# A change to a kernel

A Trainium2 kernel in Tile for eight cores. Each change is traced through the code before it is run; then its result is given, and at the end why.

## The inputs

From the reference program:

~~~python
kernel_name = 'mk_adj_resnorm_d2_adj_r2_9e34f1'
~~~

The reference program's inputs, by name, type and shape, before any split over the cores:

~~~text
x: bfloat16 [4096, 256]
adj: bfloat16 [4096, 4096]
L0_gnn_Wks: bfloat16 [8, 256, 64]
L0_gnn_Wqs: bfloat16 [8, 256, 64]
L0_gnn_Wvs: bfloat16 [8, 256, 64]
L0_gnn_Wo: bfloat16 [8, 64, 256]
L1_gnn_W_neigh: bfloat16 [256, 256]
L1_gnn_b_neigh: bfloat16 [256]
L1_gnn_W_self: bfloat16 [256, 256]
L1_gnn_b_self: bfloat16 [256]
~~~

## The kernel

This version passes the check below.

~~~python
import ml_dtypes
import numpy as np
import concourse.bass as bass
from concourse import mybir
A = mybir.AluOpType
F = mybir.ActivationFunctionType
X = mybir.AxisListType.X
BF = mybir.dt.bfloat16
F32 = mybir.dt.float32
F16 = mybir.dt.float16
U32 = mybir.dt.uint32
TA, TB = 4, 8
P = 128
NI = 4
NH = 8
NT = 32
BIG = 1.0e16
def input_shard_spec():
    return {}
def ap_of(t, offset, pattern):
    return bass.AP(t.tensor if hasattr(t, "tensor") else t, offset, pattern)
def kernel(tc, ins, outs):
    nc = tc.nc
    x, adj = ins["x"], ins["adj"]
    Wk, Wq, Wv, Wo = (ins["L0_gnn_" + n] for n in ("Wks", "Wqs", "Wvs", "Wo"))
    Wn, bn = ins["L1_gnn_W_neigh"], ins["L1_gnn_b_neigh"]
    Ws, bs = ins["L1_gnn_W_self"], ins["L1_gnn_b_self"]
    out = outs[0]
    pid = nc.sync.partition_id()
    bfn = ml_dtypes.bfloat16
    cb = np.zeros((P, 4 * P + 2), np.float32)
    cb[:, 0:P] = np.eye(P)
    kk, mm = np.meshgrid(np.arange(P), np.arange(P), indexing="ij")
    cb[:, P:2 * P] = np.where(kk < mm, 0.0, -1.0)
    cb[:, 2 * P:3 * P] = (np.arange(P) - P)[None, :]
    cb[:, 3 * P + 2:] = 1.0
    cb[:, 3 * P:3 * P + 2] = 0.0
    cb_d = nc.inline_tensor(cb.astype(bfn), name="cb_c")
    cf = np.zeros((P, P), np.float32)
    cf[:, 0:32] = (np.arange(32) % TA != 0)[None, :]
    cf[:, 32:64] = (np.arange(32) % TB != 0)[None, :]
    cf[:, 64:P] = np.concatenate([np.eye(64), np.eye(64)], 0)
    cf_d = nc.inline_tensor(cf, name="cf_c")
    xr = x[:, :].rearrange("(p i c) d -> c p i d", i=NI, c=8)
    adr = adj[:, :].rearrange("(p i c) m -> c p i m", i=NI, c=8)
    from contextlib import ExitStack
    with ExitStack() as es:
        cp = es.enter_context(tc.sbuf_pool(name="consts", bufs=1))
        wp = es.enter_context(tc.sbuf_pool(name="work", bufs=2))
        inner = es.enter_context(ExitStack())
        pp = es.enter_context(tc.psum_pool(name="ps", bufs=2))
        adjp = inner.enter_context(tc.sbuf_pool(name="adjp", bufs=1))
        ohp = inner.enter_context(tc.sbuf_pool(name="ohp", bufs=16))
        ep = inner.enter_context(tc.sbuf_pool(name="ep", bufs=4))
        b01 = cp.tile([P, 1], F32, name="b01")
        nc.vector.memset(b01[:], 0.01)
        mh5 = cp.tile([P, 1], F32, name="mh5")
        nc.vector.memset(mh5[:], -0.5)
        warm = cp.tile([P, 512], BF, name="warm")
        nc.vector.memset(warm[:], 0.0)
        tab = cp.tile([P, 1], F32, name="tab")
        nc.scalar.activation(tab[:], b01[:], F.Exp)
        aT = cp.tile([P, NI, 32, 129], F16, name="aT")
        ids = cp.tile([P, 32], F32, name="ids")
        nc.gpsimd.iota(ids[:], pattern=[[1, 32]], base=-2048, channel_multiplier=32, allow_small_or_imprecise_dtypes=True)
        for i in range(NI):
            nc.gpsimd.tensor_copy(aT[:, i, :, 64], ids[:])
        xg = cp.tile([P, NI, 12, 257], BF, name="xg")
        nc.gpsimd.memset(xg[:, :, :, 256:257], 1.0)
        def heat(n):
            for _ in range(n):
                pw = pp.tile([P, 512], F32, name="pw", tag="z3", bufs=1)
                nc.tensor.matmul(pw[:], lhsT=warm[:, 0:P], rhs=warm[:], start=True, stop=True)
        heat(12)
        ao = [adjp.tile([P, 4096], BF, name="ao", bufs=3) for i in range(NI)]
        xo = cp.tile([P, NI, 257], BF, name="xo")
        wq = cp.tile([P, 2, NH, 64], BF, name="wq")
        wk = cp.tile([P, 2, NH, 64], BF, name="wk")
        wv = cp.tile([P, 2, NH, 64], BF, name="wv")
        cbt = cp.tile([P, 4 * P + 2], BF, name="cbt")
        nc.scalar.dma_start(out=cbt[:], in_=cb_d[:, :])
        def load_w(t, w):
            for a in range(2):
                nc.scalar.dma_start(out=t[:, a], in_=w[:, a * P:(a + 1) * P, :].rearrange("h p k -> p h k"))
        def load_a(i):
            nc.sync.dma_start(out=ao[i][:], in_=adr[bass.ds(pid, 1), :, i, :].rearrange("c p m -> (c p) m"))
        load_a(0)
        load_w(wk, Wk)
        nc.sync.dma_start(out=xo[:, :, :256], in_=xr[bass.ds(pid, 1)].rearrange("c p i d -> (c p) i d"))
        load_w(wq, Wq)
        cft = cp.tile([P, P], F32, name="cft")
        nc.scalar.dma_start(out=cft[:], in_=cf_d[:, :])
        load_a(1)
        load_w(wv, Wv)
        load_a(2)
        wo = cp.tile([P, 4, 256], BF, name="wo")
        nc.scalar.dma_start(out=wo[:], in_=Wo[:, :, :].rearrange("(b t) k o -> (t k) b o", t=2))
        wn = cp.tile([P, 2, 256], BF, name="wn")
        ws = cp.tile([P, 2, 256], BF, name="ws")
        nc.scalar.dma_start(out=wn[:], in_=Wn[:, :].rearrange("(a p) d -> p a d", p=P))
        nc.scalar.dma_start(out=ws[:], in_=Ws[:, :].rearrange("(a p) d -> p a d", p=P))
        brow = cp.tile([P, 2, 256], BF, name="brow")
        nc.scalar.dma_start(out=brow[0:1, 0, :], in_=bn[None, :])
        nc.scalar.dma_start(out=brow[0:1, 1, :], in_=bs[None, :])
        load_a(3)
        dg16 = cp.tile([P, NI], BF, name="dg16")
        for i in range(NI):
            nc.sync.dma_start(out=dg16[:, i:i + 1], in_=bass.AP(adj, pid * 4097 + i * 8 * 4097, [[32 * 4097, P], [1, 1]]))
        ident, rankm, iom = cbt[:, 0:P], cbt[:, P:2 * P], cbt[:, 2 * P:3 * P]
        ones = cbt[:, 3 * P + 2:]
        nc.gpsimd.memset(xo[:, :, 256:257], 1.0)
        def copy(k, dst, src):
            (nc.scalar.copy if k else nc.vector.tensor_copy)(dst, src)
        ring = [0]
        def bank(shape, dt, wide=True):
            tags = ("m", "sc", "z0", "m", "sc", "z1", "z2", "z3") if wide else ("m",)
            ring[0] += 1
            tag = tags[ring[0] % len(tags)]
            return pp.tile(shape, dt, name="bk", tag=tag, bufs=1 if tag[0] == "z" else 2)
        def transposes(dst, srcs, k=0, wide=True):
            for j, (d, ss) in enumerate(zip(dst, srcs)):
                pt = bank([P, len(ss), P], BF, wide)
                for e, s1 in enumerate(ss):
                    nc.tensor.transpose(pt[:, e, :], s1, ident)
                copy((j + k) % 2, d, pt[:])
        wkT = cp.tile([P, 4, 256], BF, name="wkT")
        xoT = cp.tile([P, 2, NI, P], BF, name="xoT")
        qT = cp.tile([P, 4, 512], BF, name="qT")
        qp = cp.tile([P, 2, NI, 2, NH, 64], BF, name="qp")
        def head_blocks(w):
            return [[w[:, a, 2 * b:2 * b + 2, :].rearrange("p h k -> p (h k)") for a in range(2)] for b in range(4)]
        def prep_q():
            transposes([wkT[:, b].rearrange("p (a d) -> p a d", a=2) for b in range(4)], head_blocks(wk))
            transposes([xoT[:, a] for a in range(2)], [[xo[:, i, a * P:(a + 1) * P] for i in range(NI)] for a in range(2)])
            for b in range(4):
                pm = bank([P, 512], F32)
                for a in range(2):
                    nc.tensor.matmul(pm[:], lhsT=wq[:, a, 2 * b:2 * b + 2, :].rearrange("p h k -> p (h k)"),
                                     rhs=xoT[:, a].rearrange("p i q -> p (i q)"), start=(a == 0), stop=(a == 1))
                (nc.scalar.mul if b % 2 else nc.vector.tensor_scalar_mul)(qT[:, b, :], pm[:], 0.125)
            for b in range(4):
                for a in range(2):
                    pms = [bank([P, 512], F32) for h in range(2)]
                    for h in range(2):
                        r = slice(64 * h, 64 * h + 64)
                        nc.tensor.matmul(pms[h][:], lhsT=wkT[r, b, a * P:(a + 1) * P], rhs=qT[r, b, :], start=True, stop=True)
                    for h in range(2):
                        copy(h, qp[:, a, :, :, 2 * b + h, :], pms[h][:].rearrange("p (i g q) -> p i g q", i=NI, g=2))
        maskT = cp.tile([P, NI, 12, 64], BF, name="maskT")
        idx = cp.tile([P, NI, 12], U32, name="idx")
        over = cp.tile([P, NI], F32, name="over")
        selfm = cp.tile([P, NI, 64], BF, name="selfm")
        slots = cp.tile([P, NI, 64], F32, name="slots")
        idsel = cp.tile([P, 130], BF, name="idsel")
        nc.gpsimd.tensor_copy(idsel[:, 0:P], ident)
        nc.gpsimd.memset(idsel[:, P:P + 2], 0.0)
        nc.gpsimd.memset(idsel[0:64, P:P + 1], 1.0)
        nc.gpsimd.memset(idsel[64:P, P + 1:P + 2], 1.0)
        def lists_t(i, wide=False):
            v = ao[i][:].rearrange("p (m t) -> p t m", t=32)
            pres = wp.tile([P, 2, 32], BF, name="pres")
            for j, t0 in enumerate(range(0, 32, 3)):
                n = min(3, 32 - t0)
                pt = bank([P, 3, 130], F32, wide)
                for e in range(n):
                    nc.tensor.matmul(pt[:, e], lhsT=v[:, t0 + e, :], rhs=idsel[:], start=True, stop=True)
                nc.vector.tensor_scalar_min(pres[:, :, t0:t0 + n].rearrange("p g t -> p t g"), pt[:, 0:n, P:P + 2], 1.0)
                o = bass.AP(aT[:].tensor, aT[:, i, t0, 0].offset, [list(aT[:].ap[0]), [129, n], [65, 2], [1, 64]])
                copy(j % (2 if wide else 4) != 1, o, pt[:, 0:n, 0:P].rearrange("p t (g q) -> p t g q", g=2))
                yield
            incl = wp.tile([P, 64], BF, name="incl")
            pf = pres[:].rearrange("p g t -> p (g t)")
            nc.vector.tensor_tensor_scan(incl[:], cft[:, 0:64], pf, 0.0, op0=A.mult, op1=A.add)
            ps = pp.tile([P, 512], F32, name="ps", tag="m")
            nc.tensor.matmul(ps[:, 0:64], lhsT=rankm, rhs=pf, start=True, stop=False)
            nc.tensor.matmul(ps[:, 0:64], lhsT=ones, rhs=incl[:], start=False, stop=True)
            nc.vector.scalar_tensor_tensor(slots[:, i, :], pf, -128.0, ps[:, 0:64], op0=A.mult, op1=A.add)
            ov = wp.tile([P, 64], F32, name="ov")
            nc.vector.tensor_tensor_reduce(ov[:], ps[:, 0:64], pf, 1.0, 0.0, op0=A.mult, op1=A.max, accum_out=over[:, i:i + 1])
            sw = wp.tile([P, 1], F32, name="sw")
            nc.vector.tensor_scalar(sw[:], dg16[:, i:i + 1], -float(np.exp(-0.01)), 1.0, op0=A.mult, op1=A.add)
            nc.vector.tensor_scalar(selfm[:, i, :], cft[:, 64:128], sw[:], None, op0=A.mult)
            yield
        def lists_u(i):
          for n in range(3):
            pk = pp.tile([P, 4, 65], F32, name="pk", tag="m")
            for e in range(4):
                ts = [(4 * n + e) * TA + k for k in range(TA)] if n < 2 else [e * TB + k for k in range(TB)]
                for k, t in enumerate(ts):
                    col = t if n < 2 else 32 + t
                    oh = ohp.tile([P, P], BF, name="oh")
                    nc.vector.tensor_scalar(oh[:], iom, slots[:, i, col:col + 1], None, op0=A.is_equal)
                    nc.tensor.matmul(pk[:, e, :], lhsT=oh[:], rhs=aT[:, i, t, 0:65] if n < 2 else aT[:, i, t, 64:129],
                                     start=(k == 0), stop=(k == len(ts) - 1))
                    yield
            m0, i0 = (0, 64) if n < 2 else (1, 0)
            nc.vector.tensor_scalar_add(idx[:, i, 4 * n:4 * n + 4], pk[:, :, i0], 2048.0)
            nc.scalar.copy(maskT[:, i, 4 * n:4 * n + 4, :], pk[:, :, m0:m0 + 64])
            for e in range(4):
                nc.gpsimd.indirect_dma_start(out=xg[:, i, 4 * n + e, :256], out_offset=None, in_=x[:, :],
                                             in_offset=bass.IndirectOffsetOnAxis(ap=idx[:, i, 4 * n + e:4 * n + e + 1], axis=0))
        zTs = {}
        lsum = cp.tile([P, NI, 2, 4], F32, name="lsum")
        def bc(m):
            return m.unsqueeze(1).to_broadcast([P, NH, 64])
        pselfs, zs, xts = {}, {}, {}
        def qrhs(a, i, g):
            return qp[:, a, i, g].rearrange("p h q -> p (h q)")
        def attn_self(i):
            sc = pp.tile([P, 512], F32, name="sc", tag="sc")
            for a in range(2):
                for g in range(2):
                    r = slice(64 * g, 64 * g + 64)
                    nc.tensor.matmul(sc[r, :], lhsT=xoT[:, a, i, r], rhs=qrhs(a, i, g), start=(a == 0), stop=(a == 1))
            e0 = ep.tile([P, NH, 64], BF, name="e0")
            nc.scalar.activation(e0[:].rearrange("p h q -> p (h q)"), sc[:], F.Exp, bias=b01[:])
            pselfs[i] = ep.tile([P, NH, 64], BF, name="pself", bufs=2)
            nc.vector.tensor_tensor(pselfs[i][:], e0[:], bc(selfm[:, i, :]), op=A.mult)
        def fetch(i, u):
            pt = pp.tile([P, 2, P], BF, name="ptx", tag="m")
            for a in range(2):
                nc.tensor.transpose(pt[:, a, :], xg[:, i, u, a * P:(a + 1) * P], ident)
            xts[i, u] = ep.tile([P, 2, P], BF, name="xt")
            nc.scalar.copy(xts[i, u][:], pt[:])
        def zacc(z, lhs, rhs, start, stop):
            for b in range(4):
                nc.tensor.matmul(z[b][:], lhsT=lhs[:, 2 * b:2 * b + 2, :].rearrange("p h q -> p (h q)"), rhs=rhs, start=start, stop=stop)
        def attn_u(i, u):
            g = 0 if u < 8 else 1
            xt = xts.pop((i, u))
            sc = pp.tile([P, 512], F32, name="sc", tag="sc")
            for a in range(2):
                nc.tensor.matmul(sc[:], lhsT=xt[:, a, :], rhs=qrhs(a, i, g), start=(a == 0), stop=(a == 1))
            e0 = ep.tile([P, NH, 64], BF, name="e0")
            nc.scalar.activation(e0[:].rearrange("p h q -> p (h q)"), sc[:], F.Exp)
            e1 = ep.tile([P, NH, 64], BF, name="e1")
            nc.vector.tensor_tensor(e1[:], e0[:], bc(maskT[:, i, u, :]), op=A.mult)
            return e1
        def attn_z(i, u, e1):
            g = 0 if u < 8 else 1
            if u in (0, 8):
                zs[i, g] = [pp.tile([P, 257], F32, name="z%d" % b, tag="z%d" % b, bufs=1) for b in range(4)]
                r = slice(64 * g, 64 * g + 64)
                zacc(zs[i, g], pselfs[i][r], xo[r, i, :], True, False)
            zacc(zs[i, g], e1, xg[:, i, u, :], False, u in (7, 11))
            if u in (7, 11):
                finish_z(i, g)
        def finish_z(i, g):
            z = zs.pop((i, g))
            rl = wp.tile([P, 4], F32, name="rl")
            zn = ep.tile([P, 4, 256], BF, name="zn", bufs=2)
            for b in range(4):
                nc.vector.tensor_copy(lsum[:, i, g, b:b + 1], z[b][:, 256:257])
            nc.vector.reciprocal(rl[:], lsum[:, i, g, :])
            for b in range(4):
                (nc.vector.tensor_scalar_mul if b % 2 else nc.scalar.mul)(zn[:, b, :], z[b][:, :256], rl[:, b:b + 1])
            r = slice(64 * g, 64 * g + 64)
            if g == 0:
                zTs[i] = ep.tile([P, 2, NH, P], BF, name="zT", bufs=2)
            for a in range(2):
                pt = pp.tile([P, 4, P], BF, name="pt", tag="m")
                for b in range(4):
                    nc.tensor.transpose(pt[:, b, :], zn[:, b, a * P:(a + 1) * P], ident)
                copy(a, zTs[i][:, a, :, r], pt[:].rearrange("p b (h q) -> p (b h) q", h=2))
        wnT = cp.tile([P, 2, 256], BF, name="wnT")
        wsT = cp.tile([P, 2, 256], BF, name="wsT")
        def prep_n():
            for t, w in ((wnT, wn), (wsT, ws)):
                transposes([t[:, a].rearrange("p (o d) -> p o d", o=2) for a in range(2)],
                           [[w[:, o, a * P:(a + 1) * P] for o in range(2)] for a in range(2)], wide=False)
        rdeg = cp.tile([P, NI], F32, name="rdeg")
        junk = ep.tile([P, 2048], BF, name="junk", bufs=1)
        dsum = cp.tile([P, NI, 2], F32, name="dsum")
        def degree(i):
            for k in range(2):
                nc.scalar.activation(junk[:], ao[i][:, 2048 * k:2048 * k + 2048], F.Copy, accum_out=dsum[:, i, k:k + 1])
            nc.vector.scalar_tensor_tensor(rdeg[:, i:i + 1], dsum[:, i, 0:1], 1e-5, dsum[:, i, 1:2], op0=A.add, op1=A.add)
            nc.vector.reciprocal(rdeg[:, i:i + 1], rdeg[:, i:i + 1])
        def layernorm(dst, src, dst2=None):
            st = wp.tile([P, 6], F32, name="st")
            nc.vector.bn_stats(st[:], src)
            mv = wp.tile([P, 2], F32, name="mv")
            nc.vector.bn_aggr(mv[:], st[:])
            ve = wp.tile([P, 1], F32, name="ve")
            nc.vector.tensor_scalar_add(ve[:], mv[:, 1:2], 1e-5)
            rs = wp.tile([P, 1], F32, name="rs")
            nc.gpsimd.tensor_tensor(rs[:], ve[:], mh5[:], op=A.pow)
            nc.vector.tensor_scalar(dst, src, mv[:, 0:1], rs[:], op0=A.subtract, op1=A.mult)
            if dst2 is not None:
                nc.vector.tensor_scalar(dst2, src, mv[:, 0:1], rs[:], op0=A.subtract, op1=A.mult)
        mine = cp.tile([P, NI, 256], BF, name="mine")
        x1f = cp.tile([P, NI, 256], F32, name="x1f")
        every = cp.tile([P, NI, 8, 256], BF, name="every")
        wslf = cp.tile([P, NI, 256], F32, name="wslf")
        x1T = cp.tile([P, 2, NI, P], BF, name="x1T")
        def epilogue(i):
            zT = zTs.pop(i)
            po = pp.tile([P, 4, P], F32, name="po", tag="m")
            for b in range(4):
                for a in range(2):
                    for h in range(2):
                        nc.tensor.matmul(po[64 * h:64 * h + 64, b, :], lhsT=wv[:, a, 2 * b + h, :], rhs=zT[:, a, 2 * b + h, :], start=(a == 0), stop=(a == 1))
            oT = ep.tile([P, 4, P], BF, name="oT", bufs=2)
            nc.scalar.copy(oT[:], po[:])
            pm = pp.tile([P, 512], F32, name="pm", tag="m")
            for b in range(4):
                nc.tensor.matmul(pm[:, :256], lhsT=oT[:, b, :], rhs=wo[:, b, :], start=(b == 0), stop=(b == 3))
            r1 = wp.tile([P, 256], F32, name="r1")
            nc.vector.tensor_tensor(r1[:], pm[:, :256], xo[:, i, :256], op=A.add)
            layernorm(mine[:, i, :], r1[:], x1f[:, i, :])
        def self_part(i):
            transposes([x1T[:, :, i, :]], [[mine[:, i, a * P:(a + 1) * P] for a in range(2)]], wide=False)
            pn = pp.tile([P, 512], F32, name="pn", tag="m")
            for a in range(2):
                nc.tensor.matmul(pn[:, :256], lhsT=x1T[:, a, i, :], rhs=wsT[:, a, :], start=(a == 0), stop=False)
            for k in range(2):
                nc.tensor.matmul(pn[:, :256], lhsT=ones[0:1, :], rhs=brow[0:1, k, :], start=False, stop=(k == 1))
            nc.scalar.copy(wslf[:, i, :], pn[:, :256])
        def pull(gen, n):
            for _ in range(n):
                if next(gen, "end") == "end":
                    return
        pull(lists_t(0, wide=True), 99)
        g0 = lists_u(0)
        pull(g0, 16)
        prep_q()
        pull(g0, 99)
        gt = lists_t(1, wide=True)
        pull(gt, 99)
        prep_n()
        steps = [(i, u) for i in range(NI) for u in range(12)]
        for (i, u) in steps[:2]:
            fetch(i, u)
        with tc.collective(replica_groups=[list(range(8))], shared_outs=[every[:]], sems=NI) as cc:
            def send(i):
                cc.remote_dma_broadcast_einops(every[:, i], mine[:, i, :], remote_sem=cc.sems[i], repeat="R p f -> S p R f")
                cc.wait_inc(cc.sems[i], 16, acquire=[every[:, i]])
            e1s = {}
            for k, (i, u) in enumerate(steps):
                if u == 0:
                    gu = lists_u(i + 1) if i + 1 < NI else iter(())
                    gt = lists_t(i + 2) if i + 2 < NI else iter(())
                    attn_self(i)
                if k + 2 < len(steps):
                    fetch(*steps[k + 2])
                e1s[k] = attn_u(i, u)
                if k:
                    attn_z(*steps[k - 1], e1s.pop(k - 1))
                pull(gu, 6)
                pull(gt, 1)
                if u == 11:
                    pull(gu, 99)
                    pull(gt, 99)
                if u == 3 and i > 0:
                    epilogue(i - 1)
                    send(i - 1)
                if u == 7 and i > 0:
                    self_part(i - 1)
                if u == 5:
                    degree(i)
            attn_z(*steps[-1], e1s.pop(len(steps) - 1))
            epilogue(NI - 1)
            send(NI - 1)
        self_part(NI - 1)
        inner.close()
        lp = es.enter_context(tc.sbuf_pool(name="late", bufs=1))
        hT = cp.tile([P, 2, 512], BF, name="hT")
        pz = [[pp.tile([P, 512], F32, name="pz", tag="z%d" % (2 * f + a), bufs=1) for a in range(2)] for f in range(2)]
        def gather_tiles(i2, f):
            for c in range(8):
                t = c + 8 * i2
                o = bass.AP(aT[:].tensor, aT[:, 2 * f, t, 0].offset, [list(aT[:].ap[0]), [32 * 129, 2], [65, 2], [1, 64]])
                for a in range(2):
                    nc.tensor.matmul(pz[f][a][:, 0:256].rearrange("p (i g q) -> p i g q", i=2, g=2), lhsT=every[:, i2, c, a * P:(a + 1) * P],
                                     rhs=o, start=(i2 == 0 and c == 0), stop=(i2 == 3 and c == 7))
        for i2 in range(3):
            for f in range(2):
                gather_tiles(i2, f)
        mine2 = cp.tile([P, NI, 256], BF, name="mine2")
        every2 = lp.tile([P, NI, 8, 256], BF, name="every2")
        outr = out[:, :].rearrange("(p i c) d -> i p c d", i=NI, c=8)
        with tc.collective(replica_groups=[list(range(8))], shared_outs=[every2[:]], sems=NI) as cc:
            for i in range(NI):
                if i % 2 == 0:
                    gather_tiles(3, i // 2)
                    for a in range(2):
                        copy(a, hT[:, a, i * P:(i + 2) * P], pz[i // 2][a][:, 0:256])
                pn = pp.tile([P, 512], F32, name="pn", tag="sc")
                for a in range(2):
                    nc.tensor.matmul(pn[:, :256], lhsT=hT[:, a, i * P:(i + 1) * P], rhs=wnT[:, a, :], start=(a == 0), stop=(a == 1))
                hn = wp.tile([P, 256], F32, name="hn")
                nc.vector.scalar_tensor_tensor(hn[:], pn[:, :256], rdeg[:, i:i + 1], wslf[:, i, :], op0=A.mult, op1=A.add)
                r2 = wp.tile([P, 256], F32, name="r2")
                nc.vector.scalar_tensor_tensor(r2[:], hn[:], 0.0, x1f[:, i, :], op0=A.max, op1=A.add)
                layernorm(mine2[:, i, :], r2[:])
                cc.remote_dma_broadcast_einops(every2[:, i], mine2[:, i, :], remote_sem=cc.sems[i], repeat="R p f -> S p R f")
                cc.wait_inc(cc.sems[i], 16, acquire=[every2[:, i]])
        for i in range(NI):
            nc.sync.dma_start(out=outr[i], in_=every2[:, i])
~~~

## The check

Each version is built for the chip and then run in the instruction-level simulator with its race detector on. The run must end, and the outputs must be finite and agree with the reference within bounds. A version can fail by a data race, a semaphore race, a deadlock, NaN or inf, wrong values, a read of memory that it has not written, or a refusal by the build. The simulator fills memory that was never written with NaN and refuses most reads of bytes that still belong to an earlier tile. Tile gives a tile its slot at its first write; tiles of one tag take their slots in the order in which the code first writes them, while other ready work may be reordered; a deadlock over slots is found when the kernel is built. The race detector takes semaphore waits and drains, with what follows from them, as order. Queue order serves between TensorE's matmuls and transposes, except in the row-tile case below; on another engine it does not order a compute instruction's write after an earlier compute instruction's read, whatever the distance. It also counts as data races, when nothing orders them, two engines on one PSUM bank and 32-partition quadrant, reads included; two matmuls from different row tiles of one tiling mode into one bank and quadrant; and two Pool instructions in which different Q7 cores both read or both write the same 16 partitions, the cores being counted from each operand's start partition. A wait on an engine's compute instruction covers its earlier compute instructions. Most reads of SBUF or PSUM bytes last written under another tensor's name are refused, padding included.

## Change 1, to the kernel above

~~~diff
--- before.py
+++ after.py
@@ -28,13 +28,15 @@
     out = outs[0]
     pid = nc.sync.partition_id()
     bfn = ml_dtypes.bfloat16
-    cb = np.zeros((P, 4 * P + 2), np.float32)
+    cb = np.zeros((P, 5 * P + 2), np.float32)
     cb[:, 0:P] = np.eye(P)
     kk, mm = np.meshgrid(np.arange(P), np.arange(P), indexing="ij")
     cb[:, P:2 * P] = np.where(kk < mm, 0.0, -1.0)
     cb[:, 2 * P:3 * P] = (np.arange(P) - P)[None, :]
-    cb[:, 3 * P + 2:] = 1.0
-    cb[:, 3 * P:3 * P + 2] = 0.0
+    cb[:, 3 * P:4 * P] = np.eye(P)
+    cb[:64, 4 * P] = 1.0
+    cb[64:, 4 * P + 1] = 1.0
+    cb[:, 4 * P + 2:] = 1.0
     cb_d = nc.inline_tensor(cb.astype(bfn), name="cb_c")
     cf = np.zeros((P, P), np.float32)
     cf[:, 0:32] = (np.arange(32) % TA != 0)[None, :]
@@ -77,7 +79,8 @@
         wq = cp.tile([P, 2, NH, 64], BF, name="wq")
         wk = cp.tile([P, 2, NH, 64], BF, name="wk")
         wv = cp.tile([P, 2, NH, 64], BF, name="wv")
-        cbt = cp.tile([P, 4 * P + 2], BF, name="cbt")
+        nc.gpsimd.memset(xo[:, :, 256:257], 1.0)
+        cbt = cp.tile([P, 5 * P + 2], BF, name="cbt")
         nc.scalar.dma_start(out=cbt[:], in_=cb_d[:, :])
         def load_w(t, w):
             for a in range(2):
@@ -107,8 +110,7 @@
         for i in range(NI):
             nc.sync.dma_start(out=dg16[:, i:i + 1], in_=bass.AP(adj, pid * 4097 + i * 8 * 4097, [[32 * 4097, P], [1, 1]]))
         ident, rankm, iom = cbt[:, 0:P], cbt[:, P:2 * P], cbt[:, 2 * P:3 * P]
-        ones = cbt[:, 3 * P + 2:]
-        nc.gpsimd.memset(xo[:, :, 256:257], 1.0)
+        idsel, ones = cbt[:, 3 * P:4 * P + 2], cbt[:, 4 * P + 2:]
         def copy(k, dst, src):
             (nc.scalar.copy if k else nc.vector.tensor_copy)(dst, src)
         ring = [0]
@@ -138,24 +140,21 @@
                     nc.tensor.matmul(pm[:], lhsT=wq[:, a, 2 * b:2 * b + 2, :].rearrange("p h k -> p (h k)"),
                                      rhs=xoT[:, a].rearrange("p i q -> p (i q)"), start=(a == 0), stop=(a == 1))
                 (nc.scalar.mul if b % 2 else nc.vector.tensor_scalar_mul)(qT[:, b, :], pm[:], 0.125)
-            for b in range(4):
-                for a in range(2):
-                    pms = [bank([P, 512], F32) for h in range(2)]
-                    for h in range(2):
-                        r = slice(64 * h, 64 * h + 64)
-                        nc.tensor.matmul(pms[h][:], lhsT=wkT[r, b, a * P:(a + 1) * P], rhs=qT[r, b, :], start=True, stop=True)
-                    for h in range(2):
-                        copy(h, qp[:, a, :, :, 2 * b + h, :], pms[h][:].rearrange("p (i g q) -> p i g q", i=NI, g=2))
+        def prep_qp(i, wide=False):
+            for a in range(2):
+                for f in range(2):
+                    pm = bank([P, 4, P], F32, wide)
+                    for e in range(4):
+                        h = 4 * f + e
+                        r = slice(64 * (h % 2), 64 * (h % 2) + 64)
+                        nc.tensor.matmul(pm[:, e, :], lhsT=wkT[r, h // 2, a * P:(a + 1) * P], rhs=qT[r, h // 2, i * P:(i + 1) * P], start=True, stop=True)
+                    copy(f if wide else 1, qp[:, a, i, :, 4 * f:4 * f + 4, :].rearrange("p g h q -> p h g q"), pm[:].rearrange("p h (g q) -> p h g q", g=2))
+                    yield
         maskT = cp.tile([P, NI, 12, 64], BF, name="maskT")
         idx = cp.tile([P, NI, 12], U32, name="idx")
         over = cp.tile([P, NI], F32, name="over")
         selfm = cp.tile([P, NI, 64], BF, name="selfm")
         slots = cp.tile([P, NI, 64], F32, name="slots")
-        idsel = cp.tile([P, 130], BF, name="idsel")
-        nc.gpsimd.tensor_copy(idsel[:, 0:P], ident)
-        nc.gpsimd.memset(idsel[:, P:P + 2], 0.0)
-        nc.gpsimd.memset(idsel[0:64, P:P + 1], 1.0)
-        nc.gpsimd.memset(idsel[64:P, P + 1:P + 2], 1.0)
         def lists_t(i, wide=False):
             v = ao[i][:].rearrange("p (m t) -> p t m", t=32)
             pres = wp.tile([P, 2, 32], BF, name="pres")
@@ -163,7 +162,7 @@
                 n = min(3, 32 - t0)
                 pt = bank([P, 3, 130], F32, wide)
                 for e in range(n):
-                    nc.tensor.matmul(pt[:, e], lhsT=v[:, t0 + e, :], rhs=idsel[:], start=True, stop=True)
+                    nc.tensor.matmul(pt[:, e], lhsT=v[:, t0 + e, :], rhs=idsel, start=True, stop=True)
                 nc.vector.tensor_scalar_min(pres[:, :, t0:t0 + n].rearrange("p g t -> p t g"), pt[:, 0:n, P:P + 2], 1.0)
                 o = bass.AP(aT[:].tensor, aT[:, i, t0, 0].offset, [list(aT[:].ap[0]), [129, n], [65, 2], [1, 64]])
                 copy(j % (2 if wide else 4) != 1, o, pt[:, 0:n, 0:P].rearrange("p t (g q) -> p t g q", g=2))
@@ -182,23 +181,24 @@
             nc.vector.tensor_scalar(selfm[:, i, :], cft[:, 64:128], sw[:], None, op0=A.mult)
             yield
         def lists_u(i):
-          for n in range(3):
+          for us in ([0], [1], [2, 3], [4, 5, 6, 7], [8, 9], [10, 11]) if i == 0 else ([0, 1, 2, 3], [4, 5, 6, 7], [8, 9, 10, 11]):
             pk = pp.tile([P, 4, 65], F32, name="pk", tag="m")
-            for e in range(4):
-                ts = [(4 * n + e) * TA + k for k in range(TA)] if n < 2 else [e * TB + k for k in range(TB)]
+            inA = us[0] < 8
+            for e, u in enumerate(us):
+                ts = [u * TA + k for k in range(TA)] if inA else [(u - 8) * TB + k for k in range(TB)]
                 for k, t in enumerate(ts):
-                    col = t if n < 2 else 32 + t
+                    col = t if inA else 32 + t
                     oh = ohp.tile([P, P], BF, name="oh")
                     nc.vector.tensor_scalar(oh[:], iom, slots[:, i, col:col + 1], None, op0=A.is_equal)
-                    nc.tensor.matmul(pk[:, e, :], lhsT=oh[:], rhs=aT[:, i, t, 0:65] if n < 2 else aT[:, i, t, 64:129],
+                    nc.tensor.matmul(pk[:, e, :], lhsT=oh[:], rhs=aT[:, i, t, 0:65] if inA else aT[:, i, t, 64:129],
                                      start=(k == 0), stop=(k == len(ts) - 1))
                     yield
-            m0, i0 = (0, 64) if n < 2 else (1, 0)
-            nc.vector.tensor_scalar_add(idx[:, i, 4 * n:4 * n + 4], pk[:, :, i0], 2048.0)
-            nc.scalar.copy(maskT[:, i, 4 * n:4 * n + 4, :], pk[:, :, m0:m0 + 64])
-            for e in range(4):
-                nc.gpsimd.indirect_dma_start(out=xg[:, i, 4 * n + e, :256], out_offset=None, in_=x[:, :],
-                                             in_offset=bass.IndirectOffsetOnAxis(ap=idx[:, i, 4 * n + e:4 * n + e + 1], axis=0))
+            (m0, i0), n = (0, 64) if inA else (1, 0), len(us)
+            nc.vector.tensor_scalar_add(idx[:, i, us[0]:us[0] + n], pk[:, 0:n, i0], 2048.0)
+            nc.scalar.copy(maskT[:, i, us[0]:us[0] + n, :], pk[:, 0:n, m0:m0 + 64])
+            for u in us:
+                nc.gpsimd.indirect_dma_start(out=xg[:, i, u, :256], out_offset=None, in_=x[:, :],
+                                             in_offset=bass.IndirectOffsetOnAxis(ap=idx[:, i, u:u + 1], axis=0))
         zTs = {}
         lsum = cp.tile([P, NI, 2, 4], F32, name="lsum")
         def bc(m):
@@ -322,14 +322,12 @@
                     return
         pull(lists_t(0, wide=True), 99)
         g0 = lists_u(0)
-        pull(g0, 16)
+        pull(g0, 8)
         prep_q()
+        pull(prep_qp(0, wide=True), 99)
         pull(g0, 99)
-        gt = lists_t(1, wide=True)
-        pull(gt, 99)
-        prep_n()
         steps = [(i, u) for i in range(NI) for u in range(12)]
-        for (i, u) in steps[:2]:
+        for (i, u) in steps[:3]:
             fetch(i, u)
         with tc.collective(replica_groups=[list(range(8))], shared_outs=[every[:]], sems=NI) as cc:
             def send(i):
@@ -338,26 +336,32 @@
             e1s = {}
             for k, (i, u) in enumerate(steps):
                 if u == 0:
-                    gu = lists_u(i + 1) if i + 1 < NI else iter(())
-                    gt = lists_t(i + 2) if i + 2 < NI else iter(())
+                    more = i + 1 < NI
+                    gt, gu, gq = (lists_t(i + 1), lists_u(i + 1), prep_qp(i + 1)) if more else [iter(())] * 3
                     attn_self(i)
-                if k + 2 < len(steps):
-                    fetch(*steps[k + 2])
+                if k + 3 < len(steps):
+                    fetch(*steps[k + 3])
                 e1s[k] = attn_u(i, u)
-                if k:
-                    attn_z(*steps[k - 1], e1s.pop(k - 1))
-                pull(gu, 6)
-                pull(gt, 1)
+                if k > 1:
+                    attn_z(*steps[k - 2], e1s.pop(k - 2))
+                if u < 3:
+                    pull(gt, 4)
+                else:
+                    pull(gu, 8)
+                if 6 <= u < 10:
+                    pull(gq, 1)
                 if u == 11:
                     pull(gu, 99)
-                    pull(gt, 99)
-                if u == 3 and i > 0:
+                if i == 0 and u == 10:
+                    prep_n()
+                if u == 4 and i > 0:
                     epilogue(i - 1)
                     send(i - 1)
-                if u == 7 and i > 0:
+                if u == 9 and i > 0:
                     self_part(i - 1)
-                if u == 5:
+                if u == 7:
                     degree(i)
+            attn_z(*steps[-2], e1s.pop(len(steps) - 2))
             attn_z(*steps[-1], e1s.pop(len(steps) - 1))
             epilogue(NI - 1)
             send(NI - 1)
~~~

### Trace

1. The hunks, in order.
 - `cb` widens from 4P+2 to 5P+2 columns. An identity goes to 3P..4P, two half-selectors to columns 4P and 4P+1, and ones to 4P+2 onward. `cbt` grows to match.
 - The memset of `xo[:, :, 256:257]` moves earlier on GpSimd.
 - `idsel` becomes a slice of `cbt`; its tile and four Pool writes go. The `lists_t` matmul takes `rhs=idsel`.
 - The end of `prep_q` becomes the generator `prep_qp(i, wide)`, with one bank `[P, 4, P]` F32 per four heads.
 - `lists_u` takes groups `us`, with smaller groups for i == 0.
 - The driver pulls 8 instead of 16, runs `prep_qp(0)`, moves `lists_t(1)` and `prep_n` into the loop, fetches three ahead, lags `attn_z` by two, and shifts `epilogue`, `self_part` and `degree`.

2. Constants. Do the slices match? `idsel` is columns 384..513, 130 wide, equal to `pt[:, e]`. Column 512 is 1.0 for partitions 0..63 and column 513 for 64..127, as the removed memsets had it. `ones` is 514..641, 128 wide, starting at byte 1028, a multiple of 2. The DMA `out=cbt[:], in_=cb_d[:, :]` writes every column before any read. Both are bf16 in SBUF, legal for TensorE. `xo` column 256 is disjoint from the DMA's `:256`, and its memset precedes the first `zacc`. These close.

3. `lists_u` at i == 0. Groups have 1, 1, 2, 4, 2, 2 entries, and `inA = us[0] < 8` holds for the first four. For [0], `ts` = 0..3 and only `pk[:, 0, :]` is written; the reads are `pk[:, 0:n, i0]` and `pk[:, 0:n, m0:m0 + 64]` with n = 1, so no unwritten column is read. For [10, 11], `ts` is 16..23 and then 24..31, with `col` 48..63. Together the groups cover u = 0..11 once each, filling `idx`, `maskT` and `xg`.

4. Is work for i+1 ready in code order? `lists_t` yields 11 times in its loop and once at its end, 12 in all. `u < 3` pulls 4 three times, so the twelfth pull has written `slots`, `selfm` and all of `aT[:, i+1]`. `gu` starts at u = 3 with 8 pulls a step. Its first group closes on pull 17, during u = 5, and 64 matmuls are done by u = 10. `fetch(i+1, 0)` comes at u = 9. `gq` yields 4 times and is pulled at u = 6, 7, 8, 9, so `qp[:, :, i+1]` is complete before `attn_self(i+1)`. Closed.

5. Slots. Can a deeper pipeline starve a tag?
 - `xt`, 4 bufs: at step k, `fetch` makes k+3 while k, k+1 and k+2 are live, which is exactly four, and `attn_u` then pops k.
 - `e1`, 4 bufs: k, k-1 and k-2 are live, three.
 - `zT`, 2 bufs: `finish_z(i, 0)` runs at u = 9, after `epilogue(i - 1)` at u = 4. `attn_z(i-1, 11)` runs at u = 1, before that epilogue.
 - `m`, 2 bufs: an open `pk` holds one across yields, and every other user (`fetch`, `prep_q`, `prep_qp`, `prep_n`, `finish_z`, `epilogue`, `self_part`) fills and empties its own tile in turn through the other slot. `gt` ends before `gu` begins.

 No cycle appears. The `z` tags of `bank` are used wide only before the loop.

6. `prep_n` at i = 0, u = 10 precedes `self_part(0)` at i = 1, u = 9, and the late use of `wnT`. `lists_t(3)` runs at i = 2, well before `gather_tiles`. `attn_z(*steps[-2], ...)` and then `steps[-1]` finish the tail. Closed.

7. `prep_qp` at PSUM. The lines are
 `pm = bank([P, 4, P], F32, wide)`, `r = slice(64 * (h % 2), 64 * (h % 2) + 64)` and
 `nc.tensor.matmul(pm[:, e, :], lhsT=wkT[r, h // 2, ...], rhs=qT[r, h // 2, ...], start=True, stop=True)`.
 `pm` is 4·128·4 = 2048 bytes, one whole bank. First trip, a = 0, f = 0:
 - e = 0, h = 0: r = 0:64, K = 64, row tile at 0, output partitions 0..127, columns 0..127.
 - e = 1, h = 1: r = 64:128, K = 64, row tile at 64, output partitions 0..127, columns 128..255 of the same bank.
 - e = 2 returns to row tile 0, and e = 3 to row tile 64.

 Are the two writers ordered? The columns are disjoint, but the bank and all four quadrants are the same. The Trainium skill's PSUM page says different row tiles cannot access one bank at the same time, that software must keep them apart, and that two such writes into one bank and quadrant raise a collision. The row tile follows from the operands' start partition, so the pair really is of one mode (64 rows) in different tiles. The check states that queue order between TensorE instructions does not serve across row tiles.

8. Could some wait order them anyway? Between e = 0 and e = 1 no other engine touches `pm`; the only `copy` follows e = 3. Both heads read `h // 2` = 0, the same block of `wkT` and `qT`, so e = 1 gains no wait on a new producer that might depend on e = 0. The removed code had `pms = [bank([P, 512], F32) for h in range(2)]`, a separate tile for each half, each with a single row tile, which kept the halves apart. That separation is gone.

9. Do the `start=True` flags also lose data? Each matmul is a complete group, so clearing bits over the bank leaves finished bytes alone. Values would be right apart from the collision.

10. Last trip: a = 1, f = 1 for i = 3, h = 4..7, rows again 0, 64, 0, 64 in one bank. The fault repeats in every call, from `pull(prep_qp(0, wide=True), 99)` before the loop onward.

11. Other shared banks: `attn_self` uses column halves with K = 128, and `zacc` mixes one 64-row matmul with 128-row ones, a different tiling mode; the change leaves both as they were.

12. Weighing: constants, grouping, pulls and slots hold. The row-tile conflict in `prep_qp` is present on every schedule and is met before the first attention step. The forecast is a data race on the PSUM bank of `pm`, between the h = 0 and h = 1 matmuls.

Verdict before the run: it fails with a data race (chance of passing: 3 in 100).

### Result

The version failed with a data race.

~~~text
concourse.bass_interp.WorkerRaceCondition: Worker process crashed during simulation: 1 (exit code 1), 2 (exit code 1), 3 (exit code 1), 4 (exit code 1), 5 (exit code 1), 6 (exit code 1), 7 (exit code 1), 8 (exit code 1)
Worker 1 raised bass_rust.PsumBankConflict: PSUM bank conflict (core 0): PE WRITE(bk_365) and the earlier PE WRITE(bk_365) both use PSUM bank 7, partitions 0-31, and nothing orders them: the earlier instruction is PE instruction #158 and engine PE is only synchronized with PE instructions through #144. PSUM collision: two Tensor Engine matmuls from different row tiles (stationary operands at SBUF partitions 0 and 64, tiling mode 64x128) write the same PSUM bank quadrant (partitions 0-127 and 0-127) without ordering. The PE array runs different row tiles of one tiling mode concurrently; on trn2 [cut]
Prior Instruction I-366 :  PE Matmult wait:S[DVE_88]>=44 out=[dt.float32@bk_365_set:[[512, 128], [1, 128]]] in=[dt.bfloat16@qT_195_set:[[2048, 64], [1, 128]], dt.bfloat16@wkT_193_set:[[1024, 64], [1, 128]]] start_tensor_calc=True stop_tensor_calc=True tile_size=(64, 128) tile_position=(0, 0) ldweights=False  layer=timed_kernel
Current Instruction I-367 :  PE Matmult out=[dt.float32@bk_365_set+128:[[512, 128], [1, 128]]] in=[dt.bfloat16@qT_195_set+131072:[[2048, 64], [1, 128]], dt.bfloat16@wkT_193_set+65536:[[1024, 64], [1, 128]]] start_tensor_calc=True stop_tensor_calc=True tile_size=(64, 128) tile_position=(64, 0) ldweights=False  layer=timed_kernel
Prior Instruction Traceback:
File "kernel.py", line 327, in kernel
pull(prep_qp(0, wide=True), 99)
File "kernel.py", line 321, in pull
if next(gen, "end") == "end":
File "kernel.py", line 150, in prep_qp
nc.tensor.matmul(pm[:, e, :], lhsT=wkT[r, h // 2, a * P:(a + 1) * P], rhs=qT[r, h // 2, i * P:(i + 1) * P], star
~~~

## Trying a fix

Step 7 found it: `bk_365` is `pm`. I-366 (the earlier write, PE #158) and I-367 are its h = 0 and h = 1 matmuls, in bank 7 from partitions 0 and 64. The repair gives each bank heads of one parity, hence one row tile.

~~~diff
--- before.py
+++ after.py
@@ -146,8 +146,8 @@
                     pm = bank([P, 4, P], F32, wide)
                     for e in range(4):
-                        h = 4 * f + e
+                        h = 2 * e + f
                         r = slice(64 * (h % 2), 64 * (h % 2) + 64)
                         nc.tensor.matmul(pm[:, e, :], lhsT=wkT[r, h // 2, a * P:(a + 1) * P], rhs=qT[r, h // 2, i * P:(i + 1) * P], start=True, stop=True)
-                    copy(f if wide else 1, qp[:, a, i, :, 4 * f:4 * f + 4, :].rearrange("p g h q -> p h g q"), pm[:].rearrange("p h (g q) -> p h g q", g=2))
+                    copy(f if wide else 1, qp[:, a, i].rearrange("p g (e t) q -> p t e g q", t=2)[:, f], pm[:].rearrange("p h (g q) -> p h g q", g=2))
                     yield
         maskT = cp.tile([P, NI, 12, 64], BF, name="maskT")
~~~

With `h = 2 * e + f`, f = 0 uses only rows 0:64 and f = 1 only rows 64:128, in separate tiles; a reused bank waits for its `copy`. The output view steps over two heads and keeps three free dimensions, so each head lands at its index. Bank counts, pulls and yields stay the same. The remaining risk is a second fault later in the moved pipeline, which the first run never reached; the traced slots and coverage make it the smaller prospect. Chance of passing: 87 in 100.

The patched version passed the check.

The run confirms that one row tile per bank satisfies the check and that no second fault was hidden there; the patched version was not run on a chip. The patch cures the fault without a wait between the two row tiles. Each bank now reads all four blocks of `wkT` and `qT` where it read two, so the first bank also needs the last two blocks. The rest of change 1 stays. It gives up the alternation of row tiles from one matmul to the next: four from one half now precede four from the other, in the wide call into separate banks, which may still overlap where they meet.

## Why change 1 failed

The check and the Trainium skill's PSUM page decide the case: different row tiles of one tiling mode may not write one bank and quadrant unordered, and TensorE queue order does not count across them. Before the change, `pms = [bank([P, 512], F32) for h in range(2)]` protected these lines. A chip would be harmed too: the page records error 1004 at four or more fp32 columns per matmul, and these write 128.

The trace in hindsight. The forecast was right. Step 7 decided it, with the bank size, the row tiles and the shared quadrants; step 8 closed the only escape, a wait between the two matmuls. The message confirms both.

The count in step 4 holds: for i+1 the groups have 16 + 16 + 32 = 64 matmuls, and 8 pulls a step from u = 3 through u = 10 make 64 pulls.

The first result bears out step 5 on slots: a deadlock over slots is found when the kernel is built, and that version was built and reached the simulator. The patched version keeps the three-ahead fetch and the two-step lag, and passed.

To carry over. When a change packs several matmuls with operands of fewer than 128 rows into one PSUM tile, check the start partition of each operand. Writes from different row tiles of one tiling mode to one bank and quadrant conflict unless a wait or an explicit drain orders them, even where their columns are disjoint; separate banks avoid it.
